# Gated recurrent mixer, causal attention and a four-expert feed-forward layer

A Trainium2 kernel in Tile, and a series of changes to it. Each change is traced through the code, then its result is given.

`first_half` walks eight chunks of 128 time steps: `project` normalises and projects the input, `recur` steps a tanh recurrence on VectorE and ScalarE, and `mix` gates and normalises the result. For each of the four batch rows `qkv` fills `kT` and `v_all`, `look` finds each head's causal score maximum into `mx`, and `attend` forms the exponentials and sums them over keys into the single PSUM tile `av`; `look` of the next tile is interleaved with `attend` through generators. All other matmul and transpose results of `first_half` pass through the seven one-bank slots of tag "m" in `ps_m`, while `gate_in` and `gate` prepare the expert inputs and top-two weights. `second_half` reads the stored chunks back from DRAM, runs four experts and applies the last normalisation. Tracked tile dependencies and slot releases order the engines; the code writes no semaphore itself.

## The inputs

The reference program's inputs, by name, type and shape:

~~~text
L0_attn_x: float32 [4, 1024, 256]
L0_attn_W_state: float32 [256, 256]
L0_attn_b_state: float32 [256]
L0_attn_W_gate: float32 [256, 256]
L0_attn_b_gate: float32 [256]
L0_ffn_n1_w: float32 [256]
L0_ffn_n2_w: float32 [256]
L0_ffn_wq: float32 [256, 256]
L0_ffn_wk: float32 [256, 256]
L0_ffn_wv: float32 [256, 256]
L0_ffn_wo: float32 [256, 256]
L0_ffn_qn_w: float32 [16]
L0_ffn_kn_w: float32 [16]
L0_ffn_gate_w: float32 [4, 256]
L0_ffn_e0_up: float32 [512, 256]
L0_ffn_e0_down: float32 [256, 512]
L0_ffn_e1_w1: float32 [512, 256]
L0_ffn_e1_w2: float32 [512, 256]
L0_ffn_e1_down: float32 [256, 512]
L0_ffn_e2_l1: float32 [512, 256]
L0_ffn_e2_l2: float32 [512, 512]
L0_ffn_e2_l3: float32 [512, 512]
L0_ffn_e2_l4: float32 [256, 512]
L0_ffn_e3_down: float32 [256, 256]
L0_ffn_e3_up: float32 [512, 256]
L0_ffn_e3_out: float32 [256, 512]
~~~

## The kernel

This version passes the check below.

~~~python
from contextlib import ExitStack
import concourse.bass as bass
import concourse.tile as tile
from concourse import mybir
from concourse.masks import make_identity
from concourse._compat import with_exitstack
F32 = mybir.dt.float32
U32 = mybir.dt.uint32
AF = mybir.ActivationFunctionType
ALU = mybir.AluOpType
AX = mybir.AxisListType
PSUM = bass.MemoryType.PSUM
DRAM = bass.MemoryType.DRAM
P = 128
B, T, C = 4, 1024, 256
NCC = C // P
NI = T // P
H, HD = 16, 16
NHC = 4
NT = B * NI
M = 64
CO = C - M
E = 4
HID = 512
NHID = HID // P
LN_EPS = 1e-5
RMS_EPS = 1.1920929e-07
FMAX = 3.4028234663852886e38
NEG = -3.0e38
@with_exitstack
def kernel_body(
    ctx: ExitStack,
    tc: tile.TileContext,
    x: bass.AP,
    w_sg: bass.AP,
    vecs: bass.AP,
    w_qk: bass.AP,
    w_v: bass.AP,
    w_o: bass.AP,
    w_gate: bass.AP,
    e0_up: bass.AP,
    e0_down: bass.AP,
    e1_w1: bass.AP,
    e1_w2: bass.AP,
    e1_down: bass.AP,
    e2_l1: bass.AP,
    e2_l2: bass.AP,
    e2_l3: bass.AP,
    e2_l4: bass.AP,
    e3_down: bass.AP,
    e3_up: bass.AP,
    e3_out: bass.AP,
    out: bass.AP,
):
    nc = tc.nc
    const = ctx.enter_context(tc.tile_pool(name="const", bufs=1))
    stat = ctx.enter_context(tc.tile_pool(name="stat", bufs=4))
    dram = ctx.enter_context(tc.tile_pool(name="dram", bufs=1, space=DRAM))
    x1_d = [dram.tile([P, B, C], F32, name=f"x1_d{i}") for i in range(NI)]
    x2_d = [dram.tile([P, B, C], F32, name=f"x2_d{i}") for i in range(NI)]
    xfT_d = [dram.tile([P, NCC, B * P], F32, name=f"xfT_d{i}") for i in range(NI)]
    ident = const.tile([P, P], F32, name="ident")
    make_identity(nc, ident)
    mhalf = const.tile([P, 2 * H], F32, name="mhalf")
    nc.gpsimd.memset(mhalf, -0.5)
    vec = const.tile([P, 10], F32, name="vec")
    nc.sync.dma_start(vec, vecs)
    n1_w, n2_w = vec[:, 0:2], vec[:, 2:4]
    b_s = vec[:, 4:6]
    qn_w, kn_w = vec[:, 8:9], vec[:, 9:10]
    hb_g = const.tile([P, NCC], F32, name="hb_g")
    nc.vector.tensor_scalar_mul(hb_g, vec[:, 6:8], 0.5)
    wts = const.tile([P, NT, E], F32, name="wts")
    def rsqrt(var, eps, tag):
        n = var.shape[1]
        r = stat.tile([P, n], F32, tag=tag, name=tag)
        nc.gpsimd.tensor_scalar(r, var, eps, None, ALU.add)
        nc.gpsimd.tensor_tensor(r, r, mhalf[:, :n], ALU.pow)
        return r
    def moments(tiles, tag):
        mv = stat.tile([P, len(tiles), 2], F32, tag=tag, name=tag)
        for n, t in enumerate(tiles):
            st6 = stat.tile([P, 6], F32, tag="st6", name="st6")
            nc.vector.bn_stats(st6, t)
            nc.vector.bn_aggr(mv[:, n, :], st6)
        return mv
    first_half(
        tc, stat, rsqrt, moments, ident, mhalf, hb_g, wts,
        x, w_sg, w_qk, w_v, w_o, w_gate, x1_d, x2_d, xfT_d,
        n1_w, n2_w, b_s, qn_w, kn_w,
    )
    second_half(
        tc, stat, rsqrt, moments, wts,
        e0_up, e0_down, e1_w1, e1_w2, e1_down, e2_l1, e2_l2, e2_l3, e2_l4,
        e3_down, e3_up, e3_out, x1_d, x2_d, xfT_d, out,
    )
@with_exitstack
def first_half(
    ctx, tc, stat, rsqrt, moments, ident, mhalf, hb_g, wts,
    x, w_sg, w_qk, w_v, w_o, w_gate, x1_d, x2_d, xfT_d,
    n1_w, n2_w, b_s, qn_w, kn_w,
):
    nc = tc.nc
    wp = ctx.enter_context(tc.tile_pool(name="wp", bufs=1))
    cp = ctx.enter_context(tc.tile_pool(name="cp", bufs=2))
    tp = ctx.enter_context(tc.tile_pool(name="tp", bufs=3))
    ps_m = ctx.enter_context(tc.tile_pool(name="ps_m", bufs=7, space=PSUM))
    ps_a = ctx.enter_context(tc.tile_pool(name="ps_a", bufs=1, space=PSUM))
    def load(ap, shape, name, eng):
        t = wp.tile(shape, F32, name=name)
        eng.dma_start(t, ap.rearrange("(k p) n -> p k n", p=P))
        return t
    wsg = load(w_sg, [P, NCC, 2 * C], "wsg", nc.scalar)
    wqk = load(w_qk, [P, NCC, 2 * C], "wqk", nc.scalar)
    wv = load(w_v, [P, NCC, C], "wv", nc.scalar)
    wo = load(w_o, [P, NCC, CO], "wo", nc.scalar)
    wg = load(w_gate, [P, NCC, E], "wg", nc.scalar)
    mask = wp.tile([P, 4 * P], F32, name="mask")
    nc.gpsimd.memset(mask, 0.0)
    nc.gpsimd.affine_select(
        out=mask[:, 3 * P :], in_=mask[:, 3 * P :], pattern=[[-1, P]],
        compare_op=ALU.is_ge, fill=NEG, base=0, channel_multiplier=1,
    )
    low = wp.tile([P, E, E], F32, name="low")
    nlow = wp.tile([P, E, E], F32, name="nlow")
    nc.gpsimd.memset(low, 0.0)
    nc.gpsimd.memset(nlow, 1.0)
    for e in range(1, E):
        nc.gpsimd.memset(low[:, e, :e], 1.0)
        nc.gpsimd.memset(nlow[:, e, :e], 0.0)
    kT = wp.tile([P, NHC, B, T], F32, name="kT")
    v_all = wp.tile([P, B, NI, H, HD + 1], F32, name="v_all")
    nc.gpsimd.memset(
        v_all.rearrange("p b i h d -> p (b i h) d")[:, :, HD : HD + 1], 1.0
    )
    qk_pads = []
    for n in range(2):
        t = wp.tile([P, 2, H, 32], F32, name=f"qk_pad{n}")
        nc.gpsimd.memset(t, 0.0)
        nc.gpsimd.memset(t[:, 1, :, HD : HD + 1], 1.0)
        qk_pads.append(t)
    av = ps_a.tile([P, NHC, P], F32, name="av")
    nc.vector.memset(av, 0.0)
    def project(i):
        x_c = cp.tile([P, B, C], F32, tag="x_c", name=f"x_c{i}")
        nc.sync.dma_start(x_c, x[:, i * P : (i + 1) * P, :].rearrange("b p c -> p b c"))
        mv = moments([x_c[:, b, :] for b in range(B)], "mv0")
        r = rsqrt(mv[:, :, 1], LN_EPS, "r0")
        lnT = cp.tile([P, NCC, B, P], F32, tag="lnT", name=f"lnT{i}", bufs=1)
        for b2 in range(B // 2):
            pt = ps_m.tile([P, 4, P], F32, tag="m", name="pt")
            for bb in range(2):
                b = 2 * b2 + bb
                ln = tp.tile([P, C], F32, tag="row", name="ln")
                nc.vector.tensor_scalar(
                    ln, x_c[:, b, :], mv[:, b, 0:1], r[:, b : b + 1],
                    ALU.subtract, ALU.mult,
                )
                for cc in range(NCC):
                    nc.tensor.transpose(
                        pt[:, 2 * cc + bb, :], ln[:, cc * P : (cc + 1) * P], ident
                    )
            nc.scalar.copy(
                lnT[:, :, 2 * b2 : 2 * b2 + 2, :],
                pt.rearrange("p (k b) t -> p k b t", k=NCC),
            )
        st = cp.tile([P, NCC * B, P], F32, tag="st", name=f"st{i}")
        g = cp.tile([P, NCC * B, P], F32, tag="g", name=f"g{i}")
        for half in range(2):
            for dc in range(NCC):
                pp = ps_m.tile([P, B * P], F32, tag="m", name="pp")
                for cc in range(NCC):
                    nc.tensor.matmul(
                        pp,
                        lhsT=wsg[:, cc, half * C + dc * P : half * C + (dc + 1) * P],
                        rhs=lnT[:, cc].rearrange("p b t -> p (b t)"),
                        start=(cc == 0),
                        stop=(cc == NCC - 1),
                    )
                to = (g if half else st)[:, dc * B : (dc + 1) * B, :]
                to = to.rearrange("p b t -> p (b t)")
                if half:
                    nc.scalar.activation(
                        to, pp, AF.Tanh, bias=hb_g[:, dc : dc + 1], scale=0.5
                    )
                else:
                    nc.vector.tensor_scalar(to, pp, b_s[:, dc : dc + 1], None, ALU.add)
        return x_c, st, g
    def recur(st, prev):
        with tc.high_priority():
            for t in range(P):
                if prev is None:
                    nc.scalar.activation(st[:, :, t], st[:, :, t], AF.Tanh)
                else:
                    s = tp.tile([P, NCC * B], F32, tag="s", name="s")
                    nc.vector.tensor_tensor(s, st[:, :, t], prev, ALU.add)
                    nc.scalar.activation(st[:, :, t], s, AF.Tanh)
                prev = st[:, :, t]
        return prev
    def mix(i, x_c, st, g):
        nc.vector.scalar_tensor_tensor(g, g, 1.0, st, ALU.add, ALU.mult)
        pu = []
        for b in range(B):
            if b % 2 == 0:
                pu2 = ps_m.tile([P, 2, C], F32, tag="m", name="pu2")
            pu.append(pu2[:, b % 2, :])
            for cc in range(NCC):
                nc.tensor.transpose(
                    pu[b][:, cc * P : (cc + 1) * P], g[:, cc * B + b, :], ident
                )
        mv = moments(pu, "mv1")
        r = rsqrt(mv[:, :, 1], 4.0 * LN_EPS, "r1")
        x1 = cp.tile([P, B, C], F32, tag="x1", name=f"x1_{i}", bufs=1)
        for b in range(B):
            nc.vector.tensor_scalar(
                x1[:, b, :], pu[b], mv[:, b, 0:1], r[:, b : b + 1],
                ALU.subtract, ALU.mult,
            )
            nc.gpsimd.tensor_tensor(x1[:, b, :], x1[:, b, :], x_c[:, b, :], ALU.add)
        nc.sync.dma_start(x1_d[i], x1)
        mv2 = moments([x1[:, b, :] for b in range(B)], "mv2")
        r2 = rsqrt(mv2[:, :, 1], LN_EPS, "r2")
        ms = stat.tile([P, B], F32, tag="ms", name="ms")
        nc.gpsimd.tensor_tensor(ms, mv2[:, :, 1], r2, ALU.mult)
        nc.gpsimd.tensor_tensor(ms, ms, r2, ALU.mult)
        r3 = rsqrt(ms, RMS_EPS, "r3")
        xn = cp.tile([P, B, C], F32, tag="xn", name=f"xn{i}")
        for b in range(B):
            nc.vector.tensor_scalar(
                xn[:, b, :], x1[:, b, :], mv2[:, b, 0:1], r2[:, b : b + 1],
                ALU.subtract, ALU.mult,
            )
        return xn, r3
    def scaled_T(src, w, tag):
        pt = ps_m.tile([P, NCC, P], F32, tag="m", name="pt")
        for cc in range(NCC):
            nc.tensor.transpose(pt[:, cc, :], src[:, cc * P : (cc + 1) * P], ident)
        t = tp.tile([P, NCC, P], F32, tag="T", name=tag)
        nc.scalar.activation(t[:, 0, :], pt[:, 0, :], AF.Copy, scale=w[:, 0:1])
        nc.vector.tensor_scalar(t[:, 1, :], pt[:, 1, :], w[:, 1:2], None, ALU.mult)
        return t
    def qkv(i, b, xn, r3):
        h = tp.tile([P, C], F32, tag="row", name="h")
        nc.gpsimd.tensor_scalar(h, xn[:, b, :], r3[:, b : b + 1], None, ALU.mult)
        hT = scaled_T(h, n1_w, "hT")
        pqk = ps_m.tile([P, 2 * H, HD], F32, tag="m", name="pqk")
        for cc in range(NCC):
            nc.tensor.matmul(
                pqk.rearrange("p h d -> p (h d)"), lhsT=hT[:, cc, :], rhs=wqk[:, cc, :],
                start=(cc == 0), stop=(cc == NCC - 1),
            )
        pv = ps_m.tile([P, H, HD], F32, tag="m", name="pv")
        for cc in range(NCC):
            nc.tensor.matmul(
                pv.rearrange("p h d -> p (h d)"), lhsT=hT[:, cc, :], rhs=wv[:, cc, :],
                start=(cc == 0), stop=(cc == NCC - 1),
            )
        nc.scalar.copy(v_all[:, b, i, :, 0:HD], pv)
        sq = tp.tile([P, 2 * H, HD], F32, tag="sq", name="sq", bufs=1)
        nc.scalar.activation(sq, pqk, AF.Square)
        ss = stat.tile([P, 2 * H], F32, tag="ss", name="ss")
        nc.vector.tensor_reduce(ss, sq, AX.X, ALU.add)
        rq = stat.tile([P, 2 * H], F32, tag="rq", name="rq")
        nc.gpsimd.tensor_scalar(rq[:, :H], ss[:, :H], HD * RMS_EPS, None, ALU.add)
        nc.gpsimd.tensor_scalar(
            rq[:, H:], ss[:, H:], 1.0 / HD, RMS_EPS, ALU.mult, ALU.add
        )
        nc.gpsimd.tensor_tensor(rq, rq, mhalf, ALU.pow)
        pad = qk_pads[b % 2]
        nc.vector.tensor_tensor(
            pad.rearrange("p s h d -> p (s h) d")[:, :, 0:HD],
            pqk,
            rq.unsqueeze(2).to_broadcast([P, 2 * H, HD]),
            ALU.mult,
        )
        pk = ps_m.tile([P, NHC, P], F32, tag="m", name="pk")
        heads_T(pk, pad, 1)
        nc.scalar.activation(
            kT[:, :, b, i * P : (i + 1) * P], pk, AF.Copy, scale=kn_w
        )
        pq = ps_m.tile([P, NHC, P], F32, tag="m", name="pq")
        heads_T(pq, pad, 0)
        qT = tp.tile([P, NHC, P], F32, tag="qT", name="qT", bufs=2)
        nc.vector.tensor_scalar(qT, pq, qn_w, None, ALU.mult)
        return pad, qT
    def heads_T(to, pad, side):
        flat = pad.rearrange("p s h d -> p s (h d)")
        for hc in range(NHC):
            nc.tensor.transpose(to[:, hc, :], flat[:, side, hc * P : (hc + 1) * P], ident)
    slots = [slice(32 * j, 32 * j + 32) for j in range(4)]
    def look(i, b, qT, mx):
        last0 = (i // 4) * 4
        w = (i + 1 - last0) * P
        def scores(hc, k0, k1):
            ss = []
            for j in range(4):
                o = 32 * j
                s = ps_m.tile([P, 4 * P], F32, tag="m", name="s")
                nc.tensor.matmul(
                    s[:, : k1 - k0], lhsT=qT[o : o + HD, hc, :],
                    rhs=kT[o : o + HD, hc, b, k0:k1], start=True, stop=True,
                )
                ss.append(s)
            return ss
        for hc in range(NHC):
            before = None
            if last0:
                before = stat.tile([P, 4], F32, tag="before", name="before")
                for j, s in enumerate(scores(hc, 0, 4 * P)):
                    nc.vector.tensor_reduce(before[:, j : j + 1], s, AX.X, ALU.max)
            for j, s in enumerate(scores(hc, last0 * P, (i + 1) * P)):
                h = 4 * hc + j
                masked = tp.tile([P, 4 * P], F32, tag="masked", name="masked", bufs=1)
                nc.vector.tensor_tensor_reduce(
                    out=masked[:, :w], in0=s[:, :w], in1=mask[:, 4 * P - w :],
                    scale=1.0,
                    scalar=before[:, j : j + 1] if last0 else -FMAX,
                    op0=ALU.add, op1=ALU.max,
                    accum_out=mx[:, h : h + 1],
                )
            yield
    def attend(i, b, xn, pad, mx):
        nc.vector.tensor_scalar(
            pad[:, 0, :, HD : HD + 1], mx.unsqueeze(2), -1.0, None, ALU.mult
        )
        pq = ps_m.tile([P, NHC, P], F32, tag="m", name="pq")
        heads_T(pq, pad, 0)
        qm = tp.tile([P, NHC, P], F32, tag="qm", name="qm", bufs=2)
        nc.scalar.activation(qm, pq, AF.Copy, scale=qn_w)
        for hc in range(NHC):
            for k0 in range(0, i + 1, 4):
                nk = min(4, i + 1 - k0)
                sT = [ps_m.tile([P, 4, P], F32, tag="m", name="sT") for j in range(4)]
                for kk in range(nk):
                    ks = slice((k0 + kk) * P, (k0 + kk + 1) * P)
                    for j in range(4):
                        nc.tensor.matmul(
                            sT[j][:, kk, :], lhsT=kT[slots[j], hc, b, ks],
                            rhs=qm[slots[j], hc, :], start=True, stop=True,
                        )
                ex = []
                for j in range(4):
                    e = tp.tile([P, 4, P], F32, tag="ex", name="ex", bufs=8)
                    nc.scalar.activation(e[:, :nk, :], sT[j][:, :nk, :], AF.Exp)
                    if k0 + nk == i + 1:
                        diag = e[:, nk - 1, :]
                        nc.gpsimd.affine_select(
                            out=diag, in_=diag, pattern=[[1, P]],
                            compare_op=ALU.is_ge, fill=0.0, base=0,
                            channel_multiplier=-1,
                        )
                    ex.append(e)
                for kk in range(nk):
                    for j in range(4):
                        nc.tensor.matmul(
                            av[32 * j : 32 * j + HD + 1, hc, :],
                            lhsT=v_all[:, b, k0 + kk, 4 * hc + j, :],
                            rhs=ex[j][:, kk, :],
                            start=(k0 + kk == 0), stop=(k0 + kk == i),
                        )
            yield
        avT = tp.tile([P, NHC, P], F32, tag="avT", name="avT", bufs=1)
        nc.vector.tensor_copy(avT, av)
        pa = ps_m.tile([P, H, 32], F32, tag="m", name="pa")
        paf = pa.rearrange("p h d -> p (h d)")
        for hc in range(NHC):
            nc.tensor.transpose(paf[:, hc * P : (hc + 1) * P], avT[:, hc, :], ident)
        rs = stat.tile([P, H, 1], F32, tag="rs", name="rs")
        nc.vector.reciprocal(rs, pa[:, :, HD : HD + 1])
        ao = tp.tile([P, H, HD], F32, tag="row", name="ao")
        nc.vector.tensor_tensor(
            ao, pa[:, :, 0:HD], rs.to_broadcast([P, H, HD]), ALU.mult
        )
        pt = ps_m.tile([P, NCC, P], F32, tag="m", name="pt")
        aof = ao.rearrange("p h d -> p (h d)")
        for cc in range(NCC):
            nc.tensor.transpose(pt[:, cc, :], aof[:, cc * P : (cc + 1) * P], ident)
        aoT = tp.tile([P, NCC, P], F32, tag="T", name="aoT")
        nc.scalar.copy(aoT, pt)
        po = ps_m.tile([P, CO], F32, tag="m", name="po")
        for cc in range(NCC):
            nc.tensor.matmul(
                po, lhsT=aoT[:, cc, :], rhs=wo[:, cc, :],
                start=(cc == 0), stop=(cc == NCC - 1),
            )
        nc.vector.tensor_tensor(xn[:, b, M:], po, xn[:, b, M:], ALU.add)
    def gate_in(i, b, xn, lg):
        junk = tp.tile([P, C], F32, tag="junk", name="junk", bufs=1)
        ss = stat.tile([P, 1], F32, tag="ss2", name="ss2")
        nc.scalar.activation(junk, xn[:, b, :], AF.Square, accum_out=ss)
        ms = stat.tile([P, 1], F32, tag="ms2", name="ms2")
        nc.gpsimd.tensor_scalar(ms, ss, 1.0 / C, None, ALU.mult)
        r = rsqrt(ms, RMS_EPS, "r4")
        xf = tp.tile([P, C], F32, tag="row", name="xf")
        nc.gpsimd.tensor_scalar(xf, xn[:, b, :], r, None, ALU.mult)
        xfT = scaled_T(xf, n2_w, "xfT")
        nc.sync.dma_start(xfT_d[i][:, :, b * P : (b + 1) * P], xfT)
        pl = ps_m.tile([P, E], F32, tag="m", name="pl")
        for cc in range(NCC):
            nc.tensor.matmul(
                pl, lhsT=xfT[:, cc, :], rhs=wg[:, cc, :],
                start=(cc == 0), stop=(cc == NCC - 1),
            )
        nc.vector.tensor_copy(lg[:, b, :], pl)
    def gate(i, lg):
        sm = lambda name, shape=(P, B, E): stat.tile(list(shape), F32, tag=name, name=name)
        isn = sm("isn")
        nc.vector.tensor_tensor(isn, lg, lg, ALU.is_equal)
        z = sm("z")
        nc.vector.memset(z, 0.0)
        nc.vector.copy_predicated(z, isn.bitcast(U32), lg)
        nc.vector.tensor_scalar(z, z, FMAX, -FMAX, ALU.min, ALU.max)
        top = sm("top", (P, B, 1))
        nc.vector.tensor_reduce(top, z, AX.X, ALU.max)
        nc.vector.tensor_tensor(z, z, top.to_broadcast([P, B, E]), ALU.subtract)
        pr = sm("pr")
        nc.scalar.activation(pr, z, AF.Exp)
        tot = sm("tot", (P, B, 1))
        nc.vector.tensor_reduce(tot, pr, AX.X, ALU.add)
        nc.vector.reciprocal(tot, tot)
        nc.vector.tensor_tensor(pr, pr, tot.to_broadcast([P, B, E]), ALU.mult)
        gt, ge = sm("gt", (P, B, E, E)), sm("ge", (P, B, E, E))
        full = [P, B, E, E]
        of_j = pr.unsqueeze(2).to_broadcast(full)
        of_i = pr.unsqueeze(3).to_broadcast(full)
        nc.vector.tensor_tensor(gt, of_j, of_i, ALU.is_gt)
        nc.vector.tensor_tensor(ge, of_j, of_i, ALU.is_ge)
        flat = lambda t: t.rearrange("p b i j -> p b (i j)")
        over_b = lambda t: t.rearrange("p i j -> p (i j)").unsqueeze(1).to_broadcast(
            [P, B, E * E]
        )
        nc.vector.tensor_tensor(flat(gt), flat(gt), over_b(nlow), ALU.mult)
        nc.vector.tensor_tensor(flat(ge), flat(ge), over_b(low), ALU.mult)
        nc.vector.tensor_tensor(gt, gt, ge, ALU.add)
        rank = sm("rank")
        nc.vector.tensor_reduce(rank, gt, AX.X, ALU.add)
        w = wts[:, i * B : (i + 1) * B, :]
        nc.vector.scalar_tensor_tensor(w, rank, 1.5, pr, ALU.is_lt, ALU.mult)
        nc.vector.tensor_reduce(tot, w, AX.X, ALU.add)
        nc.vector.tensor_scalar(tot, tot, 1e-8, None, ALU.add)
        nc.vector.reciprocal(tot, tot)
        nc.vector.tensor_tensor(w, w, tot.to_broadcast([P, B, E]), ALU.mult)
        nc.vector.tensor_scalar(w[:, :, 1:2], w[:, :, 1:2], 0.5, None, ALU.mult)
    ahead, prev, chunk = project(0), None, None
    def start(i, b):
        nonlocal ahead, prev, chunk
        if b == 0:
            x_c, st, g = ahead
            prev = recur(st, prev)
            if i + 1 < NI:
                ahead = project(i + 1)
            lg = stat.tile([P, B, E], F32, tag="lg", name="lg")
            chunk = (*mix(i, x_c, st, g), lg)
        xn, r3, lg = chunk
        pad, qT = qkv(i, b, xn, r3)
        mx = stat.tile([P, H], F32, tag="mx", name="mx")
        return (i, b, xn, lg, pad, mx), look(i, b, qT, mx)
    def finish(i, b, xn, lg):
        gate_in(i, b, xn, lg)
        if b == B - 1:
            nc.sync.dma_start(x2_d[i], xn)
            gate(i, lg)
    tiles = [(i, b) for i in range(NI) for b in range(B)]
    this, looking = start(*tiles[0])
    for _ in looking:
        pass
    for n in range(NT):
        i, b, xn, lg, pad, mx = this
        looking = iter(())
        if n + 1 < NT:
            this, looking = start(*tiles[n + 1])
        for _ in attend(i, b, xn, pad, mx):
            next(looking, None)
        for _ in looking:
            pass
        finish(i, b, xn, lg)
@with_exitstack
def second_half(
    ctx, tc, stat, rsqrt, moments, wts,
    e0_up, e0_down, e1_w1, e1_w2, e1_down, e2_l1, e2_l2, e2_l3, e2_l4,
    e3_down, e3_up, e3_out, x1_d, x2_d, xfT_d, out,
):
    nc = tc.nc
    wp = ctx.enter_context(tc.tile_pool(name="ewp", bufs=1))
    ip = ctx.enter_context(tc.tile_pool(name="eip", bufs=2))
    hp = ctx.enter_context(tc.tile_pool(name="ehp", bufs=4))
    tp = ctx.enter_context(tc.tile_pool(name="etp", bufs=3))
    ps_h = ctx.enter_context(tc.tile_pool(name="ps_h", bufs=5, space=PSUM))
    ps_o = ctx.enter_context(tc.tile_pool(name="ps_o", bufs=3, space=PSUM))
    N = B * P
    def inputs(i):
        xfT = ip.tile([P, NCC, N], F32, tag="xfT", name=f"e_xfT{i}")
        nc.sync.dma_start(xfT, xfT_d[i])
        y = ip.tile([P, B, C], F32, tag="y", name=f"e_y{i}")
        nc.sync.dma_start(y, x2_d[i])
        x1 = ip.tile([P, B, C], F32, tag="x1", name=f"e_x1{i}")
        nc.sync.dma_start(x1, x1_d[i])
        return xfT, y, x1
    def load(ap, name):
        t = wp.tile([P, ap.shape[0] // P, ap.shape[1]], F32, name=name)
        nc.scalar.dma_start(t, ap.rearrange("(k p) n -> p k n", p=P))
        return t
    ahead = inputs(0)
    u0, d0 = load(e0_up, "u0"), load(e0_down, "d0")
    u1, v1, d1 = load(e1_w1, "u1"), load(e1_w2, "v1"), load(e1_down, "d1")
    l1, l2 = load(e2_l1, "l1"), load(e2_l2, "l2")
    l3, l4 = load(e2_l3, "l3"), load(e2_l4, "l4")
    b3, u3, d3 = load(e3_down, "b3"), load(e3_up, "u3"), load(e3_out, "d3")
    def product(w, m, src):
        ph = ps_h.tile([P, N], F32, tag="h", name="ph")
        nk = w.shape[1]
        for k in range(nk):
            nc.tensor.matmul(
                ph, lhsT=w[:, k, m * P : (m + 1) * P], rhs=src[:, k, :],
                start=(k == 0), stop=(k == nk - 1),
            )
        return ph
    def gelu(w, src):
        n = w.shape[2] // P
        t = hp.tile([P, NHID, N], F32, tag="hid", name="hid")
        for m in range(n):
            nc.scalar.activation(t[:, m, :], product(w, m, src), AF.Gelu)
        return t
    def add_out(e, i, hid, w, y):
        for b in range(B):
            po = ps_o.tile([P, CO], F32, tag="o", name="po")
            nk = w.shape[1]
            for k in range(nk):
                nc.tensor.matmul(
                    po, lhsT=hid[:, k, b * P : (b + 1) * P], rhs=w[:, k, :],
                    start=(k == 0), stop=(k == nk - 1),
                )
            nc.vector.scalar_tensor_tensor(
                y[:, b, M:], po, wts[:, i * B + b, e : e + 1], y[:, b, M:],
                ALU.mult, ALU.add,
            )
    for i in range(NI):
        xfT, y, x1 = ahead
        if i + 1 < NI:
            ahead = inputs(i + 1)
        h0 = gelu(u0, xfT)
        h1 = hp.tile([P, NHID, N], F32, tag="hid", name="h1")
        for m in range(NHID):
            pa = product(u1, m, xfT)
            pb = product(v1, m, xfT)
            t = tp.tile([P, N], F32, tag="t", name="t")
            nc.scalar.activation(t, pa, AF.Tanh, scale=0.5)
            nc.vector.scalar_tensor_tensor(t, t, 1.0, pa, ALU.add, ALU.mult)
            nc.vector.tensor_tensor(h1[:, m, :], pb, t, ALU.mult)
        add_out(0, i, h0, d0, y)
        h2 = gelu(l1, xfT)
        add_out(1, i, h1, d1, y)
        h2 = gelu(l2, h2)
        h3 = gelu(b3, xfT)
        h2 = gelu(l3, h2)
        h3 = gelu(u3, h3)
        add_out(2, i, h2, l4, y)
        add_out(3, i, h3, d3, y)
        mv = moments([y[:, b, :] for b in range(B)], "mv5")
        r = rsqrt(mv[:, :, 1], LN_EPS, "r5")
        for b in range(B):
            nc.vector.tensor_scalar(
                y[:, b, :], y[:, b, :], mv[:, b, 0:1], r[:, b : b + 1],
                ALU.subtract, ALU.mult,
            )
            nc.gpsimd.tensor_tensor(y[:, b, :], y[:, b, :], x1[:, b, :], ALU.add)
        nc.sync.dma_start(
            out[:, i * P : (i + 1) * P, :].rearrange("b p c -> p b c"), y
        )
def kernel(**inputs):
    import numpy as np
    import concourse.bacc as bacc
    from concourse.bass_utils import run_bass_kernel_spmd
    a = {k: np.asarray(v) for k, v in inputs.items()}
    ffn = {k[len("L0_ffn_") :]: v for k, v in a.items() if k.startswith("L0_ffn_")}
    att = {k[len("L0_attn_") :]: v for k, v in a.items() if k.startswith("L0_attn_")}
    def per_channel(v):
        return v.reshape(NCC, P).T
    def per_slot(v):
        slots = np.zeros((4, 32), np.float32)
        slots[:, :HD] = v
        slots[:, HD] = 1.0
        return slots.reshape(P, 1)
    vecs = np.concatenate(
        [per_channel(ffn["n1_w"]), per_channel(ffn["n2_w"]),
         per_channel(att["b_state"]), per_channel(att["b_gate"]),
         per_slot(ffn["qn_w"]), per_slot(ffn["kn_w"])],
        axis=1,
    )
    sent = {
        "x": att["x"],
        "w_sg": np.concatenate([att["W_state"].T, att["W_gate"].T], axis=1),
        "vecs": vecs,
        "w_qk": np.concatenate([ffn["wq"].T, ffn["wk"].T], axis=1),
        "w_v": ffn["wv"].T,
        "w_o": ffn["wo"].T[:, M:],
        "w_gate": ffn["gate_w"].T,
        "e0_up": ffn["e0_up"].T,
        "e0_down": ffn["e0_down"].T[:, M:],
        "e1_w1": ffn["e1_w1"].T,
        "e1_w2": ffn["e1_w2"].T,
        "e1_down": ffn["e1_down"].T[:, M:],
        "e2_l1": ffn["e2_l1"].T,
        "e2_l2": ffn["e2_l2"].T,
        "e2_l3": ffn["e2_l3"].T,
        "e2_l4": ffn["e2_l4"].T[:, M:],
        "e3_down": ffn["e3_down"].T,
        "e3_up": ffn["e3_up"].T,
        "e3_out": ffn["e3_out"].T[:, M:],
    }
    nc = bacc.Bacc("TRN2", target_bir_lowering=False, num_devices=1)
    arrays, args = {}, []
    for name, v in sent.items():
        arrays[f"in_{name}"] = np.ascontiguousarray(v)
        args.append(
            nc.dram_tensor(f"in_{name}", v.shape, F32, kind="ExternalInput").ap()
        )
    args.append(nc.dram_tensor("out_0", (B, T, C), F32, kind="ExternalOutput").ap())
    with tile.TileContext(nc) as tc:
        kernel_body(tc, *args)
    r = run_bass_kernel_spmd(nc, [arrays], core_ids=[0])
    return r.results[0]["out_0"]
~~~

## The check

Each version is built for the chip and then run in the instruction-level simulator with its race detector on. The run must end, and the outputs must be finite and agree with the reference within bounds. A version can fail by a data race (a PSUM bank conflict among them), a semaphore race, a deadlock, NaN or inf, wrong values, a read of memory that it has not written, or a refusal by the build. The simulator fills memory that was never written with NaN and refuses most reads of bytes that still belong to an earlier tile. Tile gives a tile its slot at its first write; tiles of one tag take their slots in the order in which the code first writes them, while other ready work may be reordered; a deadlock over slots is found when the kernel is built.

## Change 1, to the kernel above

~~~diff
--- before.py
+++ after.py
@@ -287,10 +287,11 @@
         flat = pad.rearrange("p s h d -> p s (h d)")
         for hc in range(NHC):
             nc.tensor.transpose(to[:, hc, :], flat[:, side, hc * P : (hc + 1) * P], ident)
-    slots = [slice(32 * j, 32 * j + 32) for j in range(4)]
-    def look(i, b, qT, mx):
+    def attend(i, b, xn, pad, qT):
         last0 = (i // 4) * 4
         w = (i + 1 - last0) * P
+        mx = stat.tile([P, H], F32, tag="mx", name="mx")
+        slots = [slice(32 * j, 32 * j + 32) for j in range(4)]
         def scores(hc, k0, k1):
             ss = []
             for j in range(4):
@@ -318,8 +319,6 @@
                     op0=ALU.add, op1=ALU.max,
                     accum_out=mx[:, h : h + 1],
                 )
-            yield
-    def attend(i, b, xn, pad, mx):
         nc.vector.tensor_scalar(
             pad[:, 0, :, HD : HD + 1], mx.unsqueeze(2), -1.0, None, ALU.mult
         )
@@ -358,7 +357,6 @@
                             rhs=ex[j][:, kk, :],
                             start=(k0 + kk == 0), stop=(k0 + kk == i),
                         )
-            yield
         avT = tp.tile([P, NHC, P], F32, tag="avT", name="avT", bufs=1)
         nc.vector.tensor_copy(avT, av)
         pa = ps_m.tile([P, H, 32], F32, tag="m", name="pa")
@@ -441,39 +439,21 @@
         nc.vector.reciprocal(tot, tot)
         nc.vector.tensor_tensor(w, w, tot.to_broadcast([P, B, E]), ALU.mult)
         nc.vector.tensor_scalar(w[:, :, 1:2], w[:, :, 1:2], 0.5, None, ALU.mult)
-    ahead, prev, chunk = project(0), None, None
-    def start(i, b):
-        nonlocal ahead, prev, chunk
-        if b == 0:
-            x_c, st, g = ahead
-            prev = recur(st, prev)
-            if i + 1 < NI:
-                ahead = project(i + 1)
-            lg = stat.tile([P, B, E], F32, tag="lg", name="lg")
-            chunk = (*mix(i, x_c, st, g), lg)
-        xn, r3, lg = chunk
-        pad, qT = qkv(i, b, xn, r3)
-        mx = stat.tile([P, H], F32, tag="mx", name="mx")
-        return (i, b, xn, lg, pad, mx), look(i, b, qT, mx)
-    def finish(i, b, xn, lg):
-        gate_in(i, b, xn, lg)
-        if b == B - 1:
-            nc.sync.dma_start(x2_d[i], xn)
-            gate(i, lg)
-    tiles = [(i, b) for i in range(NI) for b in range(B)]
-    this, looking = start(*tiles[0])
-    for _ in looking:
-        pass
-    for n in range(NT):
-        i, b, xn, lg, pad, mx = this
-        looking = iter(())
-        if n + 1 < NT:
-            this, looking = start(*tiles[n + 1])
-        for _ in attend(i, b, xn, pad, mx):
-            next(looking, None)
-        for _ in looking:
-            pass
-        finish(i, b, xn, lg)
+    prev = None
+    ahead = project(0)
+    for i in range(NI):
+        x_c, st, g = ahead
+        prev = recur(st, prev)
+        if i + 1 < NI:
+            ahead = project(i + 1)
+        xn, r3 = mix(i, x_c, st, g)
+        lg = stat.tile([P, B, E], F32, tag="lg", name="lg")
+        for b in range(B):
+            pad, qT = qkv(i, b, xn, r3)
+            attend(i, b, xn, pad, qT)
+            gate_in(i, b, xn, lg)
+        nc.sync.dma_start(x2_d[i], xn)
+        gate(i, lg)
 @with_exitstack
 def second_half(
     ctx, tc, stat, rsqrt, moments, wts,
~~~

The change folds `look` into `attend`, allocates `mx` there, and replaces the `start`/`finish` pipeline with a plain loop that finishes each tile before the next begins. Two things are to be checked: whether all sixteen columns of `mx` are written before `attend` copies them, negated, into `pad`, and whether the seven `ps_m` slots of tag "m" are released in an order that lets every later first write proceed.

`for hc in range(NHC):` now runs inside `attend`, and for every `hc` the loop over `scores(hc, last0 * P, (i + 1) * P)` takes `j` from 0 to 3. With `h = 4 * hc + j`, the sixteen writes `accum_out=mx[:, h : h + 1]` hit columns 0 to 15 once each; when `last0` is 4, `before` only supplies their starting value. All sixteen stand ahead of the `tensor_scalar` that reads `mx`, and the tracked dependency on that tile holds the read until they are done. `attend` contains no `yield`, so the plain call runs the whole body.

Tag "m" has seven one-bank slots, and `av` takes the eighth bank. The largest set of "m" tiles first written before any of them is read out is four: the `s` tiles of `scores`, or the `sT` tiles. `pqk` and `pv` overlap by two, and so do the `pu2` tiles. The tile seven first writes back therefore has every access earlier in the code, and none of those accesses needs the waiting tile. Every first write can proceed.

Verdict: it passes the check.

Result: the version passed the check.

## Change 2, on top of change 1

~~~diff
--- before.py
+++ after.py
@@ -103,8 +103,9 @@
     nc = tc.nc
     wp = ctx.enter_context(tc.tile_pool(name="wp", bufs=1))
     cp = ctx.enter_context(tc.tile_pool(name="cp", bufs=2))
-    tp = ctx.enter_context(tc.tile_pool(name="tp", bufs=3))
-    ps_m = ctx.enter_context(tc.tile_pool(name="ps_m", bufs=7, space=PSUM))
+    tp = ctx.enter_context(tc.tile_pool(name="tp", bufs=2))
+    ps_m = ctx.enter_context(tc.tile_pool(name="ps_m", bufs=3, space=PSUM))
+    ps_s = ctx.enter_context(tc.tile_pool(name="ps_s", bufs=2, space=PSUM))
     ps_a = ctx.enter_context(tc.tile_pool(name="ps_a", bufs=1, space=PSUM))
     def load(ap, shape, name, eng):
         t = wp.tile(shape, F32, name=name)
~~~

The change lowers the default `bufs` of `tp` from three to two and of `ps_m` from seven to three, and opens a two-buffer PSUM pool `ps_s`. Two things are to be checked: whether the `tp` tags "row" and "T" can serve all their tiles from two slots, and whether the four `sT` tiles of `attend` can all be written and read with three `ps_m` slots.

Tag "row" carries `ln`, `h`, `ao` and `xf`; each is written by one instruction and read only by its own two transposes, which stand ahead of the next "row" write. Tag "T" carries `hT`, last read by the `pv` matmuls, `aoT`, last read by the `po` matmuls, and `xfT`, last read by its DMA and the `pl` matmuls. Each set of reads precedes the next "T" write in the code, so two slots serve both tags. Tag "s", the third on the default, is read by its own Tanh before the next `s` is written in the code.

The first writes of `sT` are the `kk = 0` matmuls for `j` = 0 to 3, so `sT[3]` waits for one of the first three, such as `sT[0]`, to be released. That needs the Exp on `sT[0]`, hence its matmuls for `kk` up to `nk - 1`, printed later. They write a tile that already owns its slot and read only `kT` and `qm`, so they are ready work and may go ahead. The Exp takes one of eight `ex` slots, whose older users' `av` matmuls stand earlier. `sT[0]` is then free and `sT[3]` proceeds. In `scores`, `s[0]` needs only its matmul and one vector reduction. No other "m" tiles overlap by more than two. `ps_s` holds no tile.

Verdict: it passes the check.

Result: the version passed the check.

## Change 3, on top of change 1

~~~diff
--- before.py
+++ after.py
@@ -280,9 +280,13 @@
         )
         pq = ps_m.tile([P, NHC, P], F32, tag="m", name="pq")
         heads_T(pq, pad, 0)
-        qT = tp.tile([P, NHC, P], F32, tag="qT", name="qT", bufs=2)
+        qT = tp.tile([P, NHC, P], F32, tag="qT", name="qT")
         nc.vector.tensor_scalar(qT, pq, qn_w, None, ALU.mult)
         return pad, qT
+    def mhalf_of(n):
+        return mh[:, :n]
+    mh = wp.tile([P, 2 * H], F32, name="mh")
+    nc.gpsimd.memset(mh, -0.5)
     def heads_T(to, pad, side):
         flat = pad.rearrange("p s h d -> p s (h d)")
         for hc in range(NHC):
~~~

The change drops `bufs=2` from the `qT` tile so that it takes the default of `tp`, and adds a tile `mh` filled with -0.5 and a helper `mhalf_of`. Two things are to be checked: whether the SBUF pools still fit in a partition with the larger `qT` allocation and `mh`, and whether every read of the -0.5 exponent finds a tile already written.

`qT` is `[P, NHC, P]` in F32, 2048 bytes per partition, and `tp` has `bufs=3`, so its tag takes 6144 bytes. The other `tp` tags take 3072 for "row", 96 for "s", 3072 for "T", 2048 each for "sq", "masked" and "avT", 4096 for "qm", 16384 for "ex" and 1024 for "junk". That makes 40032 bytes.

With tiles rounded up to 32 bytes, `const` takes 1248, `stat` 7040 and `cp` 40960. `wp` takes 122528 plus 128 for `mh`, 122656 in all. The five pools need 211936 bytes. The SBUF page of the Trainium skill gives 224 KiB less 16 KiB of descriptor scratch, about 208 KiB, so they fit.

`rsqrt` reads `mhalf[:, :n]` and `qkv` reads `mhalf`, the `const` tile that `nc.gpsimd.memset(mhalf, -0.5)` fills in full before `first_half` is called; the tracked dependency orders each read behind that write. `mhalf_of` has no caller, and `mh` is written by its own memset and read by nothing. Every exponent read finds written data.

Verdict: it passes the check.

Result: the version passed the check.

## Change 4, on top of change 1

~~~diff
--- before.py
+++ after.py
@@ -240,7 +240,7 @@
         nc.vector.tensor_scalar(t[:, 1, :], pt[:, 1, :], w[:, 1:2], None, ALU.mult)
         return t
     def qkv(i, b, xn, r3):
-        h = tp.tile([P, C], F32, tag="row", name="h")
+        h = tp.tile([P, C], F32, tag="h", name="h")
         nc.gpsimd.tensor_scalar(h, xn[:, b, :], r3[:, b : b + 1], None, ALU.mult)
         hT = scaled_T(h, n1_w, "hT")
         pqk = ps_m.tile([P, 2 * H, HD], F32, tag="m", name="pqk")
@@ -280,7 +280,7 @@
         )
         pq = ps_m.tile([P, NHC, P], F32, tag="m", name="pq")
         heads_T(pq, pad, 0)
-        qT = tp.tile([P, NHC, P], F32, tag="qT", name="qT", bufs=2)
+        qT = tp.tile([P, NHC, P], F32, tag="qT", name="qT")
         nc.vector.tensor_scalar(qT, pq, qn_w, None, ALU.mult)
         return pad, qT
     def heads_T(to, pad, side):
~~~

The change gives the `h` tile in `qkv` its own tag "h" instead of "row" and lets `qT` take the default `bufs` of `tp`. Two things are to be checked: whether `ln`, `ao` and `xf` still get and release the "row" slots in the order of their first writes, and whether the SBUF pools open together fit in a partition with the added slots.

`ln`, `ao` and `xf` stay in tag "row", which has three slots. Each is written once and read by its own two transposes before the next "row" tile is written in the code, so the holder of a wanted slot never depends on the tile that waits for it. Taking `h` out of the sequence leaves that order intact.

A tag reserves its own slots, each sized to its largest tile. `h` is `[P, C]` in F32, 1024 bytes, so tag "h" adds three slots, 3072 bytes. `qT` is 2048 bytes and goes from two slots to three, adding 2048. The tags of `tp` took 37984 bytes and now take 43104.

`const`, `stat`, `wp` and `cp` are opened before `tp` and stay open beside it. With tiles rounded up to 32 bytes they take 1248, 7040, 122528 and 40960, together 171776. The Trainium skill's SBUF page leaves 208 KiB, 212992 bytes, once descriptor scratch is taken out. At most 41216 remain for `tp`, which needs 43104. The pool cannot be placed.

Verdict: the build refuses it.

Result: the version was refused by the build.

~~~text
ValueError: Not enough space for pool "tp" with 42.09375 kb per partition, max_allocated=0 in MemoryType.SB. There was 40.09375 kb per partition left
  Pool allocated at kernel.py:106
  line 600, in kernel: kernel_body(tc, *args)
~~~

## Change 5, on top of change 1

~~~diff
--- before.py
+++ after.py
@@ -235,7 +235,7 @@
         pt = ps_m.tile([P, NCC, P], F32, tag="m", name="pt")
         for cc in range(NCC):
             nc.tensor.transpose(pt[:, cc, :], src[:, cc * P : (cc + 1) * P], ident)
-        t = tp.tile([P, NCC, P], F32, tag="T", name=tag)
+        t = tp.tile([P, NCC, P], F32, tag=tag, name=tag)
         nc.scalar.activation(t[:, 0, :], pt[:, 0, :], AF.Copy, scale=w[:, 0:1])
         nc.vector.tensor_scalar(t[:, 1, :], pt[:, 1, :], w[:, 1:2], None, ALU.mult)
         return t
~~~

The change makes `scaled_T` use its `tag` argument as the tile's tag, so `hT` and `xfT` leave tag "T", which `aoT` keeps. Two things are to be checked: whether the SBUF pools open together fit in a partition with slots for three tags, and whether each `xfT` slot stays held until both the DMA into `xfT_d` and the gate matmuls have read it.

`scaled_T` is called with "hT" from `qkv` and with "xfT" from `gate_in`, and `aoT` still names tag "T". One tag of `[P, NCC, P]` F32 tiles, 1024 bytes each, becomes three, and each has the three slots of `tp`. That is 9216 bytes in place of 3072, so the tags of `tp` grow from 37984 to 44128 bytes per partition.

The pools opened ahead of `tp` remain open: `const` with 1248 bytes, `stat` with 7040, `wp` with 122528, more than half of it `kT` at 65536, and `cp` with 40960. They total 171776. By the SBUF page of the Trainium skill, 224 KiB less the 16 KiB descriptor scratch is 212992 bytes, which leaves at most 41216. `tp` asks for 2912 bytes more than that, so it has no place.

The `xfT` tile is read by the DMA into `xfT_d[i]` and by the `pl` matmuls; its release depends on all of its accessors, so both reads finish before its slot is given away. That ordering holds, but the allocation of `tp` has already failed.

Verdict: the build refuses it.

Result: the version was refused by the build.

~~~text
ValueError: Not enough space for pool "tp" with 43.09375 kb per partition, max_allocated=0 in MemoryType.SB. There was 40.09375 kb per partition left
  Pool allocated at kernel.py:106
  line 600, in kernel: kernel_body(tc, *args)
~~~
